# A change to a kernel

A Trainium2 kernel in raw Bass. Each change is traced through the code before it is run; then its result is given, and at the end why.

## The inputs

The reference program's inputs, by name, type and shape:

~~~text
x: float32 [10000, 768]
src: int32 [20000]
dst: int32 [20000]
L0_gnn_W0: float32 [768, 768]
L0_gnn_al0: float32 [12, 64]
L0_gnn_ar0: float32 [12, 64]
L0_gnn_b0: float32 [768]
L0_gnn_W1: float32 [768, 768]
L0_gnn_al1: float32 [12, 64]
L0_gnn_ar1: float32 [12, 64]
L0_gnn_b1: float32 [768]
L0_gnn_W2: float32 [768, 768]
L0_gnn_al2: float32 [1, 768]
L0_gnn_ar2: float32 [1, 768]
L0_gnn_b2: float32 [768]
L1_gnn_W1: float32 [1024, 768]
L1_gnn_att_src1: float32 [8, 128]
L1_gnn_att_dst1: float32 [8, 128]
L1_gnn_b1: float32 [1024]
L1_gnn_W2: float32 [768, 1024]
L1_gnn_att_src2: float32 [1, 768]
L1_gnn_att_dst2: float32 [1, 768]
L1_gnn_b2: float32 [768]
~~~

## The kernel

This version passes the check below. Parts that the changes do not touch are left out, as marked.

~~~python
from contextlib import ExitStack
import concourse.bass as bass
from concourse import mybir
ALU = mybir.AluOpType
ACT = mybir.ActivationFunctionType
F32 = mybir.dt.float32
I32 = mybir.dt.int32
AX = mybir.AxisListType.X
P = 128
NODES = 10000
TILES = (NODES + P - 1) // P
ROWS = TILES * P
EDGES = 20000
EC = (EDGES + P - 1) // P
EPAD = EC * P
D = 768
DW = 1024
SLOPE = 0.2
LN_EPS = 1e-5
FAR = 1 << 20
NONE = -2e30
FLOOR = -1e30
BUCKETS = 8
RING = 4
START, LEN, SELF, NODE, SRC = 0, 1, 2, 3, 4
ROW = 8
STEPS, FURTHER = TILES, 2 * TILES + 1
ZMAX = 1044
class Layer:
    def __init__(self, din, heads, dim, eps, residual):
        self.din, self.heads, self.dim = din, heads, dim
        self.out = heads * dim
        self.kc = din // P
        self.groups = 2 if self.out == D else 3
        self.width = -(-(self.out + 2 * heads) // (2 * self.groups)) * 2 * self.groups
        self.cols = self.width // self.groups
        self.eps, self.residual = eps, residual
LAYERS = [Layer(D, 12, 64, 1e-30, True), Layer(D, 12, 64, 1e-30, True), Layer(D, 1, 768, 1e-30, True),
          Layer(D, 8, 128, 1e-16, False), Layer(DW, 1, 768, 1e-16, False)]
AFTER = ["elu", "elu", "norm_x", "relu", "norm_y"]
class Tile:
    def __init__(self, t, par, use):
        self.t, self.par, self.use = t, par, use
    def ahead(self):
        return Tile(self.t + 1, 1 - self.par, self.use + self.par)
    def back(self, n):
        if (self.par + n) % 2 == self.par:
            return Tile(self.t - n, self.par, self.use - n // 2)
        if self.par == 1:
            return Tile(self.t - n, 0, self.use - (n - 1) // 2)
        return Tile(self.t - n, 1, self.use - (n + 1) // 2)
def tile_loop(eng, body, peel, tail=0):
    for t in range(peel):
        body(Tile(t, t % 2, t // 2))
    pairs = (TILES - peel - tail) // 2
    with eng.Fori(0, pairs) as i:
        for k in range(2):
            par = (peel + k) % 2
            body(Tile(i * 2 + (peel + k), par, i + (peel + k) // 2))
    for t in range(peel + 2 * pairs, TILES):
        body(Tile(t, t % 2, t // 2))
LAST = Tile(TILES - 1, (TILES - 1) % 2, (TILES - 1) // 2)
USES = [(TILES + 1) // 2, TILES // 2]
def gat_program(nc, x_tiles, x_rows, dst_ext, src_ext, edge_no, node_rows, ident_in, before_in,
                weights, lefts, rights, biases, out):
    with ExitStack() as ctx:
        def sb(name, shape, dt=F32):
            return ctx.enter_context(nc.sbuf_tensor(name, shape, dt))
        def sem(name):
            return ctx.enter_context(nc.semaphore(name))
        z_dram = [nc.dram_tensor(f"z{a}_rows", (ROWS, L.width), F32).ap() for a, L in enumerate(LAYERS)]
        y_dram = nc.dram_tensor("y_rows", (ROWS, D), F32).ap()
        node_tab = nc.dram_tensor("node_tab", (ROWS, ROW), I32).ap()
        place_tab = nc.dram_tensor("place_tab", (ROWS, ROW), I32).ap()
# ... lines 75 to 77 left out
        acc = sb("acc", [P, DW])
        prod = sb("prod", [P, 2, DW])
# ... lines 80 to 83 left out
        bias = sb("bias", [P, DW])
        resid = sb("resid", [P, 2, D])
        normed = sb("normed", [P, 2, D])
        ident = sb("ident", [P, P])
        before = sb("before", [P, P])
# ... lines 89 to 101 left out
        idx_tab = sb("idx_tab", [P, TILES, 4], I32)
        mask_tab = sb("mask_tab", [P, TILES, 2])
        len_tab = sb("len_tab", [P, TILES, 2])
        sched = sb("sched", [P, 3 * TILES + 3], I32)
        slots = sb("slots", [P, 4])
        gidx = sb("gidx", [P, 2, 4], I32)
        sidx = sb("sidx", [P, 2, 1], I32)
        yidx = sb("yidx", [P, 2, 1], I32)
# ... lines 110 to 122 left out
        w_s = sb("w_s", [P, 2, 12])
# ... lines 124 to 128 left out
        xslot = sb("xslot", [P, 2])
        xmask = sb("xmask", [P, 2])
        stats = sb("stats", [P, 2, 6])
        mean_var = sb("mean_var", [P, 2])
        rstd = sb("rstd", [P, 2])
        leftright = [own_nb[:, 0], own_nb[:, 1], extra, h, resid]
        onehot = normed[:, 0, 0:BUCKETS * TILES]
        running = normed[:, 1, 0:BUCKETS * TILES]
        zeros = acc[:, 0:EC]
        across = acc[:, 2 * P:7 * P]
        most = scans[:, 0:2, :].rearrange("p q c -> p (q c)")
# ... lines 140 to 145 left out
        zps = ctx.enter_context(nc.psum_tensor("zps", [P, 2, 3, 512], F32))
        tps = ctx.enter_context(nc.psum_tensor("tps", [P, 1024], F32))
# ... lines 148 to 151 left out
        x_in = [sem(f"x_in{i}") for i in range(2)]
        z0_out = [sem(f"z0_out{i}") for i in range(2)]
        bias_in = sem("bias_in")
        schain = sem("schain")
        wchain = sem("wchain")
        chain = sem("chain")
        xchain = sem("xchain")
# ... lines 159 to 162 left out
        achain = sem("achain")
# ... lines 164 to 190 left out
        acc_ready = sem("acc_ready")
        elu_ready = sem("elu_ready")
        rstd_ready = sem("rstd_ready")
        h_ready = sem("h_ready")
        normed_ready = sem("normed_ready")
# ... lines 196 to 202 left out
        def alone(eng):
            eng.sem_inc(waits_met, 1)
        def heads_of(ap, L):
            return ap.rearrange("p (h d) -> p h d", h=L.heads)
        def over_dim(ap, L):
            return ap.unsqueeze(2).to_broadcast([P, L.heads, L.dim])
        @block.sync
        def _(sp):
# ... lines 211 to 217 left out
            def load_weights(a):
                L = LAYERS[a]
                sp.dma_start(w_sb[a][:, :, 0:L.out], weights[a].rearrange("(c p) n -> p c n", p=P)).then_inc(w_in[a], 16)
                sp.dma_start(leftright[a][:, 0, 0:L.out], lefts[a].to_broadcast([P, L.out])).then_inc(w_in[a], 16)
                sp.dma_start(leftright[a][:, 1, 0:L.out], rights[a].to_broadcast([P, L.out])).then_inc(w_in[a], 16)
            def load_bias(a):
                L = LAYERS[a]
                sp.dma_start(bias[:, 0:L.out], biases[a].to_broadcast([P, L.out])).then_inc(bias_in, 16)
# ... lines 226 to 229 left out
            def store_z0(T):
                sp.wait_ge(z_ready, T.t + 1)
                sp.dma_start(z_dram[0].rearrange("(t p) n -> t p n", p=P)[bass.ds(T.t, 1)].rearrange("t p n -> (t p) n"),
                             zout[:, T.par, 0:LAYERS[0].width]).then_inc(z0_out[T.par], 16)
            def move(T):
                if not (isinstance(T.t, int) and T.t < 2):
                    sp.wait_ge(mm_done, T.t - 1)
                sp.dma_start(hT[:, T.par, 0:D], x_tiles[bass.ds(T.t, 1)].rearrange("t p n -> (t p) n")).then_inc(x_in[T.par], 16)
                if not (isinstance(T.t, int) and T.t < 2):
                    store_z0(T.back(2))
# ... lines 240 to 246 left out
        def _(pe):
            def products(a, T):
                L = LAYERS[a]
                for g in range(L.groups):
                    for c in range(L.kc):
                        mm = pe.matmul(zps[:, T.par, g, 0:L.cols], hT[:, T.par, c * P:(c + 1) * P],
                                       w_sb[a][:, c, g * L.cols:(g + 1) * L.cols],
                                       start=(c == 0), stop=(c == L.kc - 1))
                mm.then_inc(mm_done, 1)
            def first_layer(T):
                pe.wait_ge(x_in[T.par], (T.use + 1) * 16)
                if not (isinstance(T.t, int) and T.t < 2):
                    pe.wait_ge(z_ready, T.t - 1)
                products(0, T)
# ... lines 261 to 288 left out
            for a in range(1, 5):
                L = LAYERS[a]
                base = (a - 1) * TILES
                def turn_h(T):
                    pe.wait_ge(h_ready, T.t + base + 1)
                    if not (isinstance(T.t, int) and T.t + base == 0):
                        pe.wait_ge(hT_ready, T.t + base)
                    for c in range(L.kc):
                        src = normed if AFTER[a - 1] == "norm_x" else h
                        turn = pe.transpose(tps[:, c * P:(c + 1) * P], src[:, T.par, c * P:(c + 1) * P], ident[:])
                    turn.then_inc(turned, 1)
                def multiply(T):
                    pe.wait_ge(hT_ready, T.t + base + 1)
                    pe.wait_ge(z_ready, T.t + a * TILES - 1)
                    products(a, T)
                def step(T):
                    turn_h(T)
                    if not isinstance(T.t, int):
                        multiply(T.back(1))
# ... lines 308 to 310 left out
        def _(act):
            def take_z(a, T):
                L = LAYERS[a]
                act.wait_ge(mm_done, T.t + a * TILES + 1)
                act.activation(zout[:, T.par, 0:L.width].rearrange("p (g n) -> p g n", g=L.groups),
                               zps[:, T.par, 0:L.groups, 0:L.cols], ACT.Copy).then_inc(z_ready, 1)
            def first_layer(T):
                if not (isinstance(T.t, int) and T.t < 2):
                    act.wait_ge(z0_out[T.par], T.use * 16)
                take_z(0, T)
            tile_loop(act, first_layer, 3)
            act.wait_ge(tables_ready, 1)
            for a in range(5):
                L = LAYERS[a]
                base = a * TILES
                total = act.value_load(sched[0:1, STEPS + TILES:STEPS + TILES + 1], min_val=0, max_val=EDGES)
                step_base = total * a
                def weigh(T):
                    act.wait_ge(dif_ready, T.t + base + 1)
                    act.activation(p_s[:, T.par, :, 0:L.heads], dif[:, T.par, :, 0:L.heads], ACT.Exp).then_inc(exp_ready, 1)
                def weigh_extra(T):
                    n = act.value_load(sched[0:1, bass.ds(T.t, 1)], min_val=0, max_val=EDGES)
                    done = act.value_load(sched[0:1, bass.ds(T.t + STEPS, 1)], min_val=0, max_val=EDGES)
                    with act.If(n > 0):
                        with act.Fori(0, n) as j:
                            act.wait_ge(xdif_ready, step_base + done + j + 1)
                            act.activation(xp_s[:, :, 0:L.heads], xdif[:, :, 0:L.heads], ACT.Exp).then_inc(xexp_ready, 1)
                def finish(T):
                    if AFTER[a] == "elu":
                        elus = (a * TILES + T.t)
                        act.wait_ge(acc_ready, elus + 1)
                        act.activation(relus[:, 0:D], acc[:, 0:D], ACT.Relu, scale=-1.0).then_inc(achain, 1)
                        act.wait_ge(achain, elus + 1)
                        act.activation(expo[:, 0:D], relus[:, 0:D], ACT.Exp, scale=-1.0).then_inc(elu_ready, 1)
                    if AFTER[a].startswith("norm"):
                        norms = (TILES * (1 if a == 4 else 0)) + T.t
                        act.wait_ge(acc_ready, 2 * TILES + norms + 1)
                        act.activation(rstd[:, 0:1], mean_var[:, 1:2], ACT.Ln).then_inc(achain, 1)
                        act.wait_ge(achain, 2 * TILES + norms + 1)
                        act.activation(rstd[:, 1:2], rstd[:, 0:1], ACT.Exp, scale=-0.5).then_inc(rstd_ready, 1)
                def take_h(T):
                    M = LAYERS[a + 1]
                    act.wait_ge(turned, T.t + base + 1)
                    act.wait_ge(mm_done, T.t + (a + 1) * TILES - 1)
                    if AFTER[a] == "relu":
                        act.activation(hT[:, T.par, 0:M.din], tps[:, 0:M.din], ACT.Relu).then_inc(hT_ready, 1)
                    else:
                        act.activation(hT[:, T.par, 0:M.din], tps[:, 0:M.din], ACT.Copy,
                                       bias=-1.0 if AFTER[a] == "elu" else 0.0).then_inc(hT_ready, 1)
                def free_and_take_z(T, first_two):
                    if not first_two:
                        act.wait_ge(z_out[T.par], (USES[T.par] * a + T.use) * 16)
                    take_z(a + 1, T)
                def step(T):
                    weigh_extra(T)
                    finish(T)
                    if not (isinstance(T.t, int) and T.t == TILES - 1):
                        weigh(T.ahead())
                    if a < 4:
                        take_h(T)
                        if not (isinstance(T.t, int) and T.t < 2):
                            free_and_take_z(T.back(2), isinstance(T.t, int) and T.t < 4)
                weigh(Tile(0, 0, 0))
                tile_loop(act, step, 4, 1)
                if a < 4:
                    free_and_take_z(LAST.back(1), False)
                    free_and_take_z(LAST, False)
        @block.gpsimd
        def _(pool):
            def scatter(ncols, before_cols, table):
                def column(c, j):
                    pool.wait_ge(staged, c + before_cols + 1)
                    alone(pool)
                    pool.indirect_dma_start(
                        out=table, out_offset=bass.IndirectOffsetOnAxis(ap=stage[:, j, ROW:ROW + 1], axis=0),
                        in_=stage[:, j, 0:ROW], in_offset=None, bounds_check=ROWS - 1, oob_is_err=False,
                    ).then_inc(ring_out[j], 16)
# ... lines 388 to 402 left out
            def rows_of(table, target, index, signal):
                pool.indirect_dma_start(
                    out=target, out_offset=None, in_=table,
                    in_offset=bass.IndirectOffsetOnAxis(ap=index, axis=0),
                    bounds_check=ROWS - 1, oob_is_err=False).then_inc(signal, 16)
            def to_rows(table, source, index, signal):
                pool.indirect_dma_start(
                    out=table, out_offset=bass.IndirectOffsetOnAxis(ap=index, axis=0),
                    in_=source, in_offset=None, bounds_check=ROWS - 1, oob_is_err=False).then_inc(signal, 16)
            for a in range(5):
                L = LAYERS[a]
# ... lines 414 to 420 left out
                        pool.wait_ge(z_out[i], 16 * USES[i] * a)
                    if a == 4:
                        pool.wait_ge(y_out[i], 16 * USES[i])
                total = pool.value_load(sched[0:1, STEPS + TILES:STEPS + TILES + 1], min_val=0, max_val=EDGES)
                further = pool.value_load(sched[0:1, FURTHER + TILES:FURTHER + TILES + 1], min_val=0, max_val=EDGES)
                step_base, further_base = total * a, further * a
                def fetch(T):
                    if isinstance(T.t, int) and T.t < 2:
                        if a:
                            pool.wait_ge(rows_used, base)
                    else:
                        pool.wait_ge(rows_used, T.t + base - 1)
                        alone(pool)
                    pool.tensor_copy(gidx[:, T.par, :], idx_tab[:, bass.ds(T.t, 1), :].rearrange("p t k -> p (t k)")).then_inc(gcopied, 1)
                    pool.tensor_copy(glen[:], len_tab[:, bass.ds(T.t, 1), :].rearrange("p t k -> p (t k)")).then_inc(gcopied, 1)
                    pool.tensor_copy(gslot[:], slots[:, 2:4]).then_inc(gcopied, 1)
                    pool.wait_ge(gcopied, (T.t + base + 1) * 3)
                    alone(pool)
                    for k in range(2):
                        rows_of(z_dram[a], own_nb[:, T.par, k, 0:L.width], gidx[:, T.par, k:k + 1], gathered[T.par])
                    if norm:
                        rows_of(x_rows if a == 2 else y_dram, resid[:, T.par, :], gidx[:, T.par, 0:1], gathered[T.par])
                def fetch_extra(T):
                    n = pool.value_load(sched[0:1, bass.ds(T.t, 1)], min_val=0, max_val=EDGES)
                    done = pool.value_load(sched[0:1, bass.ds(T.t + STEPS, 1)], min_val=0, max_val=EDGES)
                    done_further = pool.value_load(sched[0:1, bass.ds(T.t + FURTHER, 1)], min_val=0, max_val=EDGES)
                    with pool.If(n > 0):
                        pool.wait_ge(extra_used, step_base + done + 1)
                        alone(pool)
                        for k in range(2):
                            rows_of(z_dram[a], extra[:, k, 0:L.width], gidx[:, T.par, 2 + k:3 + k], extra_in)
                    with pool.If(n > 1):
                        with pool.Fori(1, n) as j:
                            g = further_base + done_further + j - 1
                            pool.tensor_scalar(gfar[:], gslot[:], glen[:, 0:1], float(FAR), ALU.is_ge, ALU.mult).then_inc(gchain, 1)
                            pool.tensor_scalar(gedge_f[:], gslot[:], glen[:, 1:2], None, ALU.add).then_inc(gchain, 1)
                            pool.memset(gsrc[:], FAR).then_inc(gchain, 1)
                            pool.wait_ge(gchain, g * 6 + 3)
                            alone(pool)
                            pool.tensor_tensor(gedge_f[:], gedge_f[:], gfar[:], ALU.add).then_inc(gchain, 1)
                            pool.tensor_scalar(gslot[:], gslot[:], 2.0, None, ALU.add).then_inc(gchain, 1)
                            pool.wait_ge(gchain, g * 6 + 5)
                            alone(pool)
                            pool.tensor_copy(gedge[:], gedge_f[:]).then_inc(gchain, 1)
                            pool.wait_ge(gchain, g * 6 + 6)
                            alone(pool)
                            for k in range(2):
                                pool.indirect_dma_start(
                                    out=gsrc[:, k:k + 1], out_offset=None, in_=src_ext.rearrange("(n o) -> n o", o=1),
                                    in_offset=bass.IndirectOffsetOnAxis(ap=gedge[:, k:k + 1], axis=0),
                                    bounds_check=EDGES - 1, oob_is_err=False).then_inc(src_in, 16)
                            pool.wait_ge(src_in, g * 32 + 32)
                            alone(pool)
                            pool.wait_ge(extra_used, step_base + done + j + 1)
                            alone(pool)
                            for k in range(2):
                                rows_of(z_dram[a], extra[:, k, 0:L.width], gsrc[:, k:k + 1], extra_in)
                            pool.wait_ge(extra_in, (step_base + done + j) * 32 + 32)
                            alone(pool)
                def spread_z(T):
                    pool.wait_ge(z_ready, T.t + base + TILES + 1)
                    alone(pool)
                    pool.tensor_copy(sidx[:, T.par, :], idx_tab[:, bass.ds(T.t, 1), 0:1].rearrange("p t k -> p (t k)")).then_inc(scopied, 1)
                    pool.wait_ge(scopied, T.t + base + 1)
                    alone(pool)
                    to_rows(z_dram[a + 1], zout[:, T.par, 0:LAYERS[a + 1].width], sidx[:, T.par, :], z_out[T.par])
                def spread_y(T):
                    pool.wait_ge(normed_ready, T.t + norms + 1)
                    alone(pool)
                    pool.tensor_copy(yidx[:, T.par, :], idx_tab[:, bass.ds(T.t, 1), 0:1].rearrange("p t k -> p (t k)")).then_inc(ycopied, 1)
                    pool.wait_ge(ycopied, T.t + norms + 1)
                    alone(pool)
                    to_rows(y_dram if a == 2 else out, normed[:, T.par, :], yidx[:, T.par, :], y_out[T.par])
                def step(T):
                    fetch(T)
                    fetch_extra(T)
                    if norm and not (isinstance(T.t, int) and T.t < 1):
                        spread_y(T.back(1))
                    if a < 4 and not (isinstance(T.t, int) and T.t < 3):
                        spread_z(T.back(3))
                tile_loop(pool, step, 3)
                if norm:
                    spread_y(LAST)
                if a < 4:
                    for n in (2, 1, 0):
                        spread_z(LAST.back(n))
            for i in range(2):
                pool.wait_ge(y_out[i], 16 * 2 * USES[i])
        @block.vector
        def _(dve):
            chained = [0]
            def link(ins):
                ins.then_inc(chain, 1)
                chained[0] += 1
                dve.wait_ge(chain, chained[0])
# ... lines 516 to 518 left out
            link(dve.memset(carried[:], 0.0))
            for k in range(4):
                link(dve.memset(slots[:, k:k + 1], float(k + 1)))
            for a, L in enumerate(LAYERS):
                used = L.out + 2 * L.heads
                if used < L.width:
                    link(dve.memset(w_sb[a][:, :, used:L.width], 0.0))
# ... lines 526 to 561 left out
            def wlink(ins, at):
                ins.then_inc(wchain, 1)
                dve.wait_ge(wchain, at)
            def score_columns(a):
                L = LAYERS[a]
# ... lines 567 to 578 left out
                def column(c, j, turn):
                    if not (isinstance(turn, int) and turn == 0):
                        dve.wait_ge(ring_out[j], turn * 16)
                    dve.tensor_copy(stage[:, j, :], source[:, bass.ds(c, 1), :].rearrange("p t k -> p (t k)")).then_inc(staged, 1)
# ... lines 583 to 631 left out
            dve.wait_ge(lens_turned, 1)
            dve.tensor_reduce(most[0:TILES, 0:1], tps[0:TILES, 0:P], AX, ALU.max).then_inc(most_ready, 1)
            dve.wait_ge(most_turned, 1)
            link(dve.memset(sched[:], 0))
            link(dve.memset(most[0:1, :], 0.0))
            link(dve.tensor_copy(sched[0:1, 0:TILES], tps[0:1, 512:512 + TILES]))
            link(dve.tensor_scalar(sched[0:1, 0:TILES], sched[0:1, 0:TILES], 1, None, ALU.logical_shift_right))
            link(dve.tensor_copy(most[0:1, 0:TILES], sched[0:1, 0:TILES]))
            link(dve.tensor_tensor_scan(most[0:1, STEPS + 1:STEPS + 1 + TILES], one_row[0:1, 0:TILES], most[0:1, 0:TILES],
                                        0.0, ALU.mult, ALU.add))
# ... lines 642 to 649 left out
            for a in range(5):
                L = LAYERS[a]
                H = L.heads
                norm = AFTER[a].startswith("norm")
                base = a * TILES
                rows_a = 3 if norm else 2
                total = dve.value_load(sched[0:1, STEPS + TILES:STEPS + TILES + 1], min_val=0, max_val=EDGES)
                step_base = total * a
                per_tile = [0]
                dve.wait_ge(bias_in, 16 * (a + 1))
                def weighted(target, rows, weight, add):
                    if H == 1:
                        if add:
                            return [lambda: dve.scalar_tensor_tensor(target, rows, weight, target, ALU.mult, ALU.add)]
                        return [lambda: dve.tensor_scalar(target, rows, weight, None, ALU.mult)]
                    if not add:
                        return [lambda: dve.tensor_tensor(heads_of(target, L), heads_of(rows, L), over_dim(weight, L), ALU.mult)]
                    return [lambda: dve.tensor_tensor(heads_of(prod[:, 0, 0:L.out], L), heads_of(rows, L), over_dim(weight, L), ALU.mult),
                            lambda: dve.tensor_tensor(target, target, prod[:, 0, 0:L.out], ALU.add)]
                def pair(ap):
                    return ap.unsqueeze(1).to_broadcast([P, 2, H])
                total_ = acc[:, 0:L.out]
                def own_er(T):
                    return own_nb[:, T.par, 0, L.out + H:L.out + 2 * H]
                def linker(signal, start, here):
                    def link(ins):
                        ins.then_inc(signal, 1)
                        here[0] += 1
                        dve.wait_ge(signal, start + here[0])
                    return link
                def scores(T):
                    here = [0]
                    link = linker(schain, (T.t + base) * 4, here)
                    dve.wait_ge(gathered[T.par], (T.use * rows_a + (rows_before[T.par] + rows_a)) * 16)
                    rows = own_nb[:, T.par]
                    e = e_s[:, :, 0:H]
                    link(dve.tensor_tensor(e, rows[:, :, L.out:L.out + H], pair(own_er(T)), ALU.add))
                    link(dve.scalar_tensor_tensor(e, e, SLOPE, e, ALU.mult, ALU.max))
                    link(dve.tensor_tensor(e, e, mask_tab[:, bass.ds(T.t, 1), :].rearrange("p t k -> p (t k)").unsqueeze(2).to_broadcast([P, 2, H]), ALU.add))
                    link(dve.scalar_tensor_tensor(m_s[:, T.par, 0:H], e_s[:, 0, 0:H], FLOOR, e_s[:, 1, 0:H], ALU.max, ALU.max))
                    assert here[0] == 4
                    dve.tensor_tensor(dif[:, T.par, :, 0:H], e, pair(m_s[:, T.par, 0:H]), ALU.subtract).then_inc(dif_ready, 1)
                def sums(T, link):
                    rows = own_nb[:, T.par]
                    link(dve.tensor_copy(xslot[:], slots[:, 0:2]))
                    dve.wait_ge(exp_ready, T.t + base + 1)
                    p2 = p_s[:, T.par, :, 0:H]
                    link(dve.scalar_tensor_tensor(den[:, 0, 0:H], p2[:, 0, :], L.eps, p2[:, 1, :], ALU.add, ALU.add))
                    link(dve.reciprocal(rden[:, 0:H], den[:, 0, 0:H]))
                    link(dve.tensor_tensor(w_s[:, :, 0:H], p2, pair(rden[:, 0:H]), ALU.mult))
                    if L.residual:
                        link(dve.tensor_scalar(w_s[:, 0, 0:H], w_s[:, 0, 0:H], 1.0, None, ALU.add))
                    if H == 1:
                        link(dve.scalar_tensor_tensor(total_, rows[:, 0, 0:L.out], w_s[:, 0, 0:1], bias[:, 0:L.out], ALU.mult, ALU.add))
                        link(dve.scalar_tensor_tensor(total_, rows[:, 1, 0:L.out], w_s[:, 1, 0:1], total_, ALU.mult, ALU.add))
                    else:
                        link(dve.tensor_tensor(prod[:, :, 0:L.out].rearrange("p k (h d) -> p k h d", h=H),
                                               rows[:, :, 0:L.out].rearrange("p k (h d) -> p k h d", h=H),
                                               w_s[:, :, 0:H].unsqueeze(3).to_broadcast([P, 2, H, L.dim]), ALU.mult))
                        link(dve.tensor_tensor(total_, prod[:, 0, 0:L.out], prod[:, 1, 0:L.out], ALU.add))
                    n = dve.value_load(sched[0:1, bass.ds(T.t, 1)], min_val=0, max_val=EDGES)
                    done = dve.value_load(sched[0:1, bass.ds(T.t + STEPS, 1)], min_val=0, max_val=EDGES)
                    with dve.If(n > 0):
                        with dve.Fori(0, n) as j:
                            extra_step(T, done, j)
                X_LINKS = [23, 23, 21, 20, 20]
                def extra_step(T, done, j):
                    here = [0]
                    link = linker(xchain, total * sum(X_LINKS[:a]) + (done + j) * X_LINKS[a], here)
                    dve.wait_ge(extra_in, (step_base + done + j) * 32 + 32)
                    e = xe_s[:, :, 0:H]
                    m0, m1 = m_s[:, T.par, 0:H], xm_s[:, 0:H]
                    link(dve.tensor_scalar(xmask[:], xslot[:], len_tab[:, bass.ds(T.t, 1), 0:1].rearrange("p t k -> p (t k)"), NONE, ALU.is_ge, ALU.mult))
                    link(dve.tensor_scalar(xslot[:], xslot[:], 2.0, None, ALU.add))
                    link(dve.tensor_tensor(e, extra[:, :, L.out:L.out + H], pair(own_er(T)), ALU.add))
                    link(dve.scalar_tensor_tensor(e, e, SLOPE, e, ALU.mult, ALU.max))
                    link(dve.tensor_tensor(e, e, xmask[:].unsqueeze(2).to_broadcast([P, 2, H]), ALU.add))
                    link(dve.tensor_tensor(m1, xe_s[:, 0, 0:H], m0, ALU.max))
                    link(dve.tensor_tensor(m1, xe_s[:, 1, 0:H], m1, ALU.max))
                    link(dve.tensor_tensor(xdif[:, 0:2, 0:H], e, pair(m1), ALU.subtract))
                    dve.tensor_tensor(xdif[:, 2, 0:H], m0, m1, ALU.subtract).then_inc(xdif_ready, 1)
                    dve.wait_ge(xexp_ready, step_base + done + j + 1)
                    link(dve.tensor_copy(m0, m1))
                    link(dve.tensor_tensor(den[:, 1, 0:H], den[:, 0, 0:H], xp_s[:, 2, 0:H], ALU.mult))
                    link(dve.tensor_tensor(rden[:, 0:H], xp_s[:, 0, 0:H], xp_s[:, 1, 0:H], ALU.add))
                    link(dve.tensor_tensor(den[:, 0, 0:H], den[:, 1, 0:H], rden[:, 0:H], ALU.add))
                    link(dve.reciprocal(rden[:, 0:H], den[:, 0, 0:H]))
                    link(dve.tensor_tensor(xw_s[:, 2, 0:H], den[:, 1, 0:H], rden[:, 0:H], ALU.mult))
                    link(dve.tensor_tensor(xw_s[:, 0:2, 0:H], xp_s[:, 0:2, 0:H], pair(rden[:, 0:H]), ALU.mult))
                    for make in weighted(total_, total_, xw_s[:, 2, 0:H], False):
                        link(make())
                    for k in range(2):
                        for make in weighted(total_, extra[:, k, 0:L.out], xw_s[:, k, 0:H], True):
                            link(make())
                    if L.residual or H == 1:
                        link(dve.tensor_scalar(xw_s[:, 3, 0:H], xw_s[:, 2, 0:H], -1.0, 1.0, ALU.mult, ALU.add))
                    if L.residual:
                        for make in weighted(total_, own_nb[:, T.par, 0, 0:L.out], xw_s[:, 3, 0:H], True):
                            link(make())
                    if H == 1:
                        for make in weighted(total_, bias[:, 0:L.out], xw_s[:, 3, 0:H], True):
                            link(make())
                    dve.sem_inc(extra_used, 1)
                    assert here[0] == X_LINKS[a], (a, here)
                def settle(T, link):
                    v = total_
                    if norm:
                        link(dve.tensor_tensor(v, v, resid[:, T.par, :], ALU.add))
                    if AFTER[a] == "relu":
                        dve.wait_ge(turned, T.t + base - 1)
                        dve.tensor_tensor(h[:, T.par, 0:L.out], v, bias[:, 0:L.out], ALU.add).then_inc(h_ready, 1)
                        dve.wait_ge(h_ready, T.t + base + 1)
                    elif H > 1:
                        link(dve.tensor_tensor(v, v, bias[:, 0:L.out], ALU.add))
                    if norm:
                        for g in range(2):
                            link(dve.bn_stats(stats[:, g, :], v[:, g * (D // 2):(g + 1) * (D // 2)]))
                        alone(dve)
                        link(dve.bn_aggr(mean_var[:], stats[:].rearrange("p g s -> p (g s)")))
                        dve.tensor_scalar(mean_var[:, 1:2], mean_var[:, 1:2], LN_EPS, None, ALU.add).then_inc(acc_ready, 1)
                    if AFTER[a] == "elu":
                        dve.sem_inc(acc_ready, 1)
                    dve.sem_inc(rows_used, 1)
                def finish(T):
                    v = total_
                    norms = T.t + TILES * (1 if a == 4 else 0)
                    if AFTER[a] == "elu":
                        dve.wait_ge(elu_ready, T.t + base + 1)
                        if a > 0 or not (isinstance(T.t, int) and T.t < 2):
                            dve.wait_ge(turned, T.t + base - 1)
                        dve.scalar_tensor_tensor(h[:, T.par, 0:D], v, 0.0, expo[:, 0:D], ALU.max, ALU.add).then_inc(h_ready, 1)
                        dve.wait_ge(h_ready, T.t + base + 1)
                    if norm:
                        dve.wait_ge(rstd_ready, norms + 1)
                        if a == 2:
                            dve.wait_ge(turned, T.t + base - 1)
                            if not (isinstance(T.t, int) and T.t < 2):
                                dve.wait_ge(y_out[T.par], T.use * 16)
                        else:
                            dve.wait_ge(y_out[T.par], (T.use + USES[T.par]) * 16)
                        dve.tensor_scalar(normed[:, T.par, :], v, mean_var[:, 0:1], rstd[:, 1:2], ALU.subtract, ALU.mult).then_inc(normed_ready, 1)
                        dve.wait_ge(normed_ready, norms + 1)
                        if a == 2:
                            dve.sem_inc(h_ready, 1)
                def tile(T):
                    here = [0]
                    link = linker(chain, T.t * per_tile[0] + links_before, here)
                    sums(T, link)
                    settle(T, link)
                    if not (isinstance(T.t, int) and T.t == TILES - 1):
                        scores(T.ahead())
                    finish(T)
                    per_tile[0] = here[0]
                scores(Tile(0, 0, 0))
                tile_loop(dve, tile, 2, 1)
                links_before += TILES * per_tile[0]
                for i in range(2):
                    rows_before[i] += rows_a * USES[i]
def ring_uses(cols, j):
    return cols // RING + (1 if j < cols % RING else 0)
_WEIGHTS = ["L0_gnn_W0", "L0_gnn_W1", "L0_gnn_W2", "L1_gnn_W1", "L1_gnn_W2"]
_LEFTS = ["L0_gnn_al0", "L0_gnn_al1", "L0_gnn_al2", "L1_gnn_att_src1", "L1_gnn_att_src2"]
_RIGHTS = ["L0_gnn_ar0", "L0_gnn_ar1", "L0_gnn_ar2", "L1_gnn_att_dst1", "L1_gnn_att_dst2"]
_BIASES = ["L0_gnn_b0", "L0_gnn_b1", "L0_gnn_b2", "L1_gnn_b1", "L1_gnn_b2"]
def kernel(**inputs):
# ... lines 815 to 819 left out
    def give(name, a):
        a = np.ascontiguousarray(a)
        arrays["in_" + name] = a
        aps[name] = nc.dram_tensor("in_" + name, a.shape, mybir.dt.from_np(a.dtype), kind="ExternalInput").ap()
# ... lines 824 to 842 left out
    out = nc.dram_tensor("out_rows", (ROWS, D), F32, kind="ExternalOutput").ap()
# ... lines 844 to 849 left out
~~~

## The check

Each version is built for the chip and then run in the instruction-level simulator with its race detector on. The run must end, and the outputs must be finite and agree with the reference within bounds. A version can fail by a data race, a semaphore race, a deadlock, NaN or inf, wrong values, a read of memory that it has not written, or a refusal by the build. The simulator fills memory that was never written with NaN and refuses most reads of bytes that still belong to an earlier tile. The race detector takes semaphore waits and drains, with what follows from them, as order. Queue order serves between TensorE's matmuls and transposes, except in the row-tile case below; on another engine it does not order a compute instruction's write after an earlier compute instruction's read, whatever the distance. It also counts as data races, when nothing orders them, two engines on one PSUM bank and 32-partition quadrant, reads included; two matmuls from different row tiles of one tiling mode into one bank and quadrant; and two Pool instructions in which different Q7 cores both read or both write the same 16 partitions, the cores being counted from each operand's start partition. A wait on an engine's compute instruction covers its earlier compute instructions. Most reads of SBUF or PSUM bytes last written under another tensor's name are refused, padding included.

## Change 1, to the kernel above

~~~diff
--- before.py
+++ after.py
@@ -20,11 +20,13 @@
 FAR = 1 << 20
 NONE = -2e30
 FLOOR = -1e30
+RSQRT_BITS = 0x5F3759DF
 BUCKETS = 8
 RING = 4
 START, LEN, SELF, NODE, SRC = 0, 1, 2, 3, 4
 ROW = 8
 STEPS, FURTHER = TILES, 2 * TILES + 1
+STEPPED, FURTHERED, LINKED = 3 * TILES + 2, 3 * TILES + 3, 3 * TILES + 4
 ZMAX = 1044
 class Layer:
     def __init__(self, din, heads, dim, eps, residual):
@@ -44,6 +46,8 @@
     def ahead(self):
         return Tile(self.t + 1, 1 - self.par, self.use + self.par)
     def back(self, n):
+        if n == 0:
+            return self
         if (self.par + n) % 2 == self.par:
             return Tile(self.t - n, self.par, self.use - n // 2)
         if self.par == 1:
@@ -102,8 +106,8 @@
         idx_tab = sb("idx_tab", [P, TILES, 4], I32)
         mask_tab = sb("mask_tab", [P, TILES, 2])
         len_tab = sb("len_tab", [P, TILES, 2])
-        sched = sb("sched", [P, 3 * TILES + 3], I32)
-        slots = sb("slots", [P, 4])
+        sched = sb("sched", [P, 3 * TILES + 5], I32)
+        slots = sb("slots", [P, 5])
         gidx = sb("gidx", [P, 2, 4], I32)
         sidx = sb("sidx", [P, 2, 1], I32)
         yidx = sb("yidx", [P, 2, 1], I32)
@@ -129,8 +133,8 @@
         xslot = sb("xslot", [P, 2])
         xmask = sb("xmask", [P, 2])
         stats = sb("stats", [P, 2, 6])
-        mean_var = sb("mean_var", [P, 2])
-        rstd = sb("rstd", [P, 2])
+        mean_var = sb("mean_var", [P, 2, 2])
+        rstd = sb("rstd", [P, 2, 4], I32)
         leftright = [own_nb[:, 0], own_nb[:, 1], extra, h, resid]
         onehot = normed[:, 0, 0:BUCKETS * TILES]
         running = normed[:, 1, 0:BUCKETS * TILES]
@@ -152,6 +156,7 @@
         x_in = [sem(f"x_in{i}") for i in range(2)]
         z0_out = [sem(f"z0_out{i}") for i in range(2)]
         bias_in = sem("bias_in")
+        nchain = sem("nchain")
         schain = sem("schain")
         wchain = sem("wchain")
         chain = sem("chain")
@@ -322,16 +327,18 @@
             act.wait_ge(tables_ready, 1)
             for a in range(5):
                 L = LAYERS[a]
+                norm = AFTER[a].startswith("norm")
                 base = a * TILES
+                stepped = act.value_load(sched[0:1, STEPPED:STEPPED + 1], min_val=0, max_val=TILES)
                 total = act.value_load(sched[0:1, STEPS + TILES:STEPS + TILES + 1], min_val=0, max_val=EDGES)
                 step_base = total * a
                 def weigh(T):
                     act.wait_ge(dif_ready, T.t + base + 1)
                     act.activation(p_s[:, T.par, :, 0:L.heads], dif[:, T.par, :, 0:L.heads], ACT.Exp).then_inc(exp_ready, 1)
                 def weigh_extra(T):
-                    n = act.value_load(sched[0:1, bass.ds(T.t, 1)], min_val=0, max_val=EDGES)
-                    done = act.value_load(sched[0:1, bass.ds(T.t + STEPS, 1)], min_val=0, max_val=EDGES)
-                    with act.If(n > 0):
+                    with act.If(stepped > T.t):
+                        n = act.value_load(sched[0:1, bass.ds(T.t, 1)], min_val=1, max_val=EDGES)
+                        done = act.value_load(sched[0:1, bass.ds(T.t + STEPS, 1)], min_val=0, max_val=EDGES)
                         with act.Fori(0, n) as j:
                             act.wait_ge(xdif_ready, step_base + done + j + 1)
                             act.activation(xp_s[:, :, 0:L.heads], xdif[:, :, 0:L.heads], ACT.Exp).then_inc(xexp_ready, 1)
@@ -345,9 +352,20 @@
                     if AFTER[a].startswith("norm"):
                         norms = (TILES * (1 if a == 4 else 0)) + T.t
                         act.wait_ge(acc_ready, 2 * TILES + norms + 1)
-                        act.activation(rstd[:, 0:1], mean_var[:, 1:2], ACT.Ln).then_inc(achain, 1)
-                        act.wait_ge(achain, 2 * TILES + norms + 1)
-                        act.activation(rstd[:, 1:2], rstd[:, 0:1], ACT.Exp, scale=-0.5).then_inc(rstd_ready, 1)
+                        v = mean_var[:, T.par, 1:2]
+                        y, y2, vy2, c = (rstd[:, T.par, k:k + 1].bitcast(F32) for k in range(4))
+                        at = norms * 11 + 2 * TILES
+                        for k in range(3):
+                            steps = [lambda: act.activation(y2, y, ACT.Square),
+                                     lambda: act.activation(vy2, y2, ACT.Copy, scale=v),
+                                     lambda: act.activation(c, vy2, ACT.Identity, scale=-0.5, bias=slots[:, 4:5]),
+                                     lambda: act.activation(y, c, ACT.Copy, scale=y)]
+                            for m, make in enumerate(steps):
+                                if k == 2 and m == 3:
+                                    make().then_inc(rstd_ready, 1)
+                                else:
+                                    make().then_inc(achain, 1)
+                                    act.wait_ge(achain, at + (4 * k + m + 1))
                 def take_h(T):
                     M = LAYERS[a + 1]
                     act.wait_ge(turned, T.t + base + 1)
@@ -361,18 +379,26 @@
                     if not first_two:
                         act.wait_ge(z_out[T.par], (USES[T.par] * a + T.use) * 16)
                     take_z(a + 1, T)
+                late = 1 if norm else 0
                 def step(T):
                     weigh_extra(T)
-                    finish(T)
+                    if not norm:
+                        finish(T)
                     if not (isinstance(T.t, int) and T.t == TILES - 1):
                         weigh(T.ahead())
+                    if norm:
+                        finish(T)
                     if a < 4:
-                        take_h(T)
-                        if not (isinstance(T.t, int) and T.t < 2):
-                            free_and_take_z(T.back(2), isinstance(T.t, int) and T.t < 4)
+                        if not (isinstance(T.t, int) and T.t < late):
+                            take_h(T.back(late))
+                        if not (isinstance(T.t, int) and T.t < 2 + late):
+                            free_and_take_z(T.back(2 + late), isinstance(T.t, int) and T.t < 4 + late)
                 weigh(Tile(0, 0, 0))
-                tile_loop(act, step, 4, 1)
+                tile_loop(act, step, 5, 1)
                 if a < 4:
+                    if late:
+                        take_h(LAST)
+                        free_and_take_z(LAST.back(2), False)
                     free_and_take_z(LAST.back(1), False)
                     free_and_take_z(LAST, False)
         @block.gpsimd
@@ -421,6 +447,8 @@
                         pool.wait_ge(z_out[i], 16 * USES[i] * a)
                     if a == 4:
                         pool.wait_ge(y_out[i], 16 * USES[i])
+                stepped = pool.value_load(sched[0:1, STEPPED:STEPPED + 1], min_val=0, max_val=TILES)
+                furthered = pool.value_load(sched[0:1, FURTHERED:FURTHERED + 1], min_val=0, max_val=TILES)
                 total = pool.value_load(sched[0:1, STEPS + TILES:STEPS + TILES + 1], min_val=0, max_val=EDGES)
                 further = pool.value_load(sched[0:1, FURTHER + TILES:FURTHER + TILES + 1], min_val=0, max_val=EDGES)
                 step_base, further_base = total * a, further * a
@@ -441,15 +469,16 @@
                     if norm:
                         rows_of(x_rows if a == 2 else y_dram, resid[:, T.par, :], gidx[:, T.par, 0:1], gathered[T.par])
                 def fetch_extra(T):
-                    n = pool.value_load(sched[0:1, bass.ds(T.t, 1)], min_val=0, max_val=EDGES)
-                    done = pool.value_load(sched[0:1, bass.ds(T.t + STEPS, 1)], min_val=0, max_val=EDGES)
-                    done_further = pool.value_load(sched[0:1, bass.ds(T.t + FURTHER, 1)], min_val=0, max_val=EDGES)
-                    with pool.If(n > 0):
+                    with pool.If(stepped > T.t):
+                        done = pool.value_load(sched[0:1, bass.ds(T.t + STEPS, 1)], min_val=0, max_val=EDGES)
                         pool.wait_ge(extra_used, step_base + done + 1)
                         alone(pool)
                         for k in range(2):
                             rows_of(z_dram[a], extra[:, k, 0:L.width], gidx[:, T.par, 2 + k:3 + k], extra_in)
-                    with pool.If(n > 1):
+                    with pool.If(furthered > T.t):
+                        n = pool.value_load(sched[0:1, bass.ds(T.t, 1)], min_val=2, max_val=EDGES)
+                        done = pool.value_load(sched[0:1, bass.ds(T.t + STEPS, 1)], min_val=0, max_val=EDGES)
+                        done_further = pool.value_load(sched[0:1, bass.ds(T.t + FURTHER, 1)], min_val=0, max_val=EDGES)
                         with pool.Fori(1, n) as j:
                             g = further_base + done_further + j - 1
                             pool.tensor_scalar(gfar[:], gslot[:], glen[:, 0:1], float(FAR), ALU.is_ge, ALU.mult).then_inc(gchain, 1)
@@ -491,18 +520,20 @@
                     pool.wait_ge(ycopied, T.t + norms + 1)
                     alone(pool)
                     to_rows(y_dram if a == 2 else out, normed[:, T.par, :], yidx[:, T.par, :], y_out[T.par])
+                lag = 5 if norm else 4
                 def step(T):
                     fetch(T)
                     fetch_extra(T)
-                    if norm and not (isinstance(T.t, int) and T.t < 1):
-                        spread_y(T.back(1))
-                    if a < 4 and not (isinstance(T.t, int) and T.t < 3):
-                        spread_z(T.back(3))
-                tile_loop(pool, step, 3)
+                    if norm and not (isinstance(T.t, int) and T.t < 3):
+                        spread_y(T.back(3))
+                    if a < 4 and not (isinstance(T.t, int) and T.t < lag):
+                        spread_z(T.back(lag))
+                tile_loop(pool, step, 5)
                 if norm:
-                    spread_y(LAST)
+                    for n in (2, 1, 0):
+                        spread_y(LAST.back(n))
                 if a < 4:
-                    for n in (2, 1, 0):
+                    for n in range(lag - 1, -1, -1):
                         spread_z(LAST.back(n))
             for i in range(2):
                 pool.wait_ge(y_out[i], 16 * 2 * USES[i])
@@ -519,6 +550,7 @@
             link(dve.memset(carried[:], 0.0))
             for k in range(4):
                 link(dve.memset(slots[:, k:k + 1], float(k + 1)))
+            link(dve.memset(slots[:, 4:5], 1.5))
             for a, L in enumerate(LAYERS):
                 used = L.out + 2 * L.heads
                 if used < L.width:
@@ -635,6 +667,10 @@
             link(dve.memset(sched[:], 0))
             link(dve.memset(most[0:1, :], 0.0))
             link(dve.tensor_copy(sched[0:1, 0:TILES], tps[0:1, 512:512 + TILES]))
+            for least, place in ((1, LINKED), (2, STEPPED), (4, FURTHERED)):
+                link(dve.tensor_scalar(most[0:1, 0:TILES], tps[0:1, 512:512 + TILES], float(least), None, ALU.is_ge))
+                link(dve.tensor_reduce(most[0:1, place:place + 1], most[0:1, 0:TILES], AX, ALU.add))
+                link(dve.tensor_copy(sched[0:1, place:place + 1], most[0:1, place:place + 1]))
             link(dve.tensor_scalar(sched[0:1, 0:TILES], sched[0:1, 0:TILES], 1, None, ALU.logical_shift_right))
             link(dve.tensor_copy(most[0:1, 0:TILES], sched[0:1, 0:TILES]))
             link(dve.tensor_tensor_scan(most[0:1, STEPS + 1:STEPS + 1 + TILES], one_row[0:1, 0:TILES], most[0:1, 0:TILES],
@@ -653,6 +689,8 @@
                 norm = AFTER[a].startswith("norm")
                 base = a * TILES
                 rows_a = 3 if norm else 2
+                stepped = dve.value_load(sched[0:1, STEPPED:STEPPED + 1], min_val=0, max_val=TILES)
+                linked = dve.value_load(sched[0:1, LINKED:LINKED + 1], min_val=0, max_val=TILES)
                 total = dve.value_load(sched[0:1, STEPS + TILES:STEPS + TILES + 1], min_val=0, max_val=EDGES)
                 step_base = total * a
                 per_tile = [0]
@@ -668,7 +706,8 @@
                             lambda: dve.tensor_tensor(target, target, prod[:, 0, 0:L.out], ALU.add)]
                 def pair(ap):
                     return ap.unsqueeze(1).to_broadcast([P, 2, H])
-                total_ = acc[:, 0:L.out]
+                def total_of(T):
+                    return prod[:, T.par, 0:D] if norm else acc[:, 0:L.out]
                 def own_er(T):
                     return own_nb[:, T.par, 0, L.out + H:L.out + 2 * H]
                 def linker(signal, start, here):
@@ -690,6 +729,7 @@
                     assert here[0] == 4
                     dve.tensor_tensor(dif[:, T.par, :, 0:H], e, pair(m_s[:, T.par, 0:H]), ALU.subtract).then_inc(dif_ready, 1)
                 def sums(T, link):
+                    total_ = total_of(T)
                     rows = own_nb[:, T.par]
                     link(dve.tensor_copy(xslot[:], slots[:, 0:2]))
                     dve.wait_ge(exp_ready, T.t + base + 1)
@@ -701,20 +741,25 @@
                         link(dve.tensor_scalar(w_s[:, 0, 0:H], w_s[:, 0, 0:H], 1.0, None, ALU.add))
                     if H == 1:
                         link(dve.scalar_tensor_tensor(total_, rows[:, 0, 0:L.out], w_s[:, 0, 0:1], bias[:, 0:L.out], ALU.mult, ALU.add))
-                        link(dve.scalar_tensor_tensor(total_, rows[:, 1, 0:L.out], w_s[:, 1, 0:1], total_, ALU.mult, ALU.add))
+                        with dve.If(linked > T.t):
+                            dve.scalar_tensor_tensor(total_, rows[:, 1, 0:L.out], w_s[:, 1, 0:1], total_, ALU.mult, ALU.add).then_inc(nchain, 1)
+                        with dve.Else():
+                            dve.sem_inc(nchain, 1)
+                        dve.wait_ge(nchain, T.t + base + 1)
                     else:
                         link(dve.tensor_tensor(prod[:, :, 0:L.out].rearrange("p k (h d) -> p k h d", h=H),
                                                rows[:, :, 0:L.out].rearrange("p k (h d) -> p k h d", h=H),
                                                w_s[:, :, 0:H].unsqueeze(3).to_broadcast([P, 2, H, L.dim]), ALU.mult))
                         link(dve.tensor_tensor(total_, prod[:, 0, 0:L.out], prod[:, 1, 0:L.out], ALU.add))
-                    n = dve.value_load(sched[0:1, bass.ds(T.t, 1)], min_val=0, max_val=EDGES)
-                    done = dve.value_load(sched[0:1, bass.ds(T.t + STEPS, 1)], min_val=0, max_val=EDGES)
-                    with dve.If(n > 0):
+                    with dve.If(stepped > T.t):
+                        n = dve.value_load(sched[0:1, bass.ds(T.t, 1)], min_val=1, max_val=EDGES)
+                        done = dve.value_load(sched[0:1, bass.ds(T.t + STEPS, 1)], min_val=0, max_val=EDGES)
                         with dve.Fori(0, n) as j:
                             extra_step(T, done, j)
                 X_LINKS = [23, 23, 21, 20, 20]
                 def extra_step(T, done, j):
                     here = [0]
+                    total_ = total_of(T)
                     link = linker(xchain, total * sum(X_LINKS[:a]) + (done + j) * X_LINKS[a], here)
                     dve.wait_ge(extra_in, (step_base + done + j) * 32 + 32)
                     e = xe_s[:, :, 0:H]
@@ -752,7 +797,7 @@
                     dve.sem_inc(extra_used, 1)
                     assert here[0] == X_LINKS[a], (a, here)
                 def settle(T, link):
-                    v = total_
+                    v = total_of(T)
                     if norm:
                         link(dve.tensor_tensor(v, v, resid[:, T.par, :], ALU.add))
                     if AFTER[a] == "relu":
@@ -765,13 +810,16 @@
                         for g in range(2):
                             link(dve.bn_stats(stats[:, g, :], v[:, g * (D // 2):(g + 1) * (D // 2)]))
                         alone(dve)
-                        link(dve.bn_aggr(mean_var[:], stats[:].rearrange("p g s -> p (g s)")))
-                        dve.tensor_scalar(mean_var[:, 1:2], mean_var[:, 1:2], LN_EPS, None, ALU.add).then_inc(acc_ready, 1)
+                        mv, guess = mean_var[:, T.par, :], rstd[:, T.par, 0:1]
+                        link(dve.bn_aggr(mv, stats[:].rearrange("p g s -> p (g s)")))
+                        link(dve.tensor_scalar(mv[:, 1:2], mv[:, 1:2], LN_EPS, None, ALU.add))
+                        link(dve.tensor_scalar(guess, mv[:, 1:2].bitcast(I32), 1, None, ALU.logical_shift_right))
+                        dve.tensor_scalar(guess, guess, -1.0, float(RSQRT_BITS), ALU.mult, ALU.add).then_inc(acc_ready, 1)
                     if AFTER[a] == "elu":
                         dve.sem_inc(acc_ready, 1)
                     dve.sem_inc(rows_used, 1)
                 def finish(T):
-                    v = total_
+                    v = total_of(T)
                     norms = T.t + TILES * (1 if a == 4 else 0)
                     if AFTER[a] == "elu":
                         dve.wait_ge(elu_ready, T.t + base + 1)
@@ -787,7 +835,7 @@
                                 dve.wait_ge(y_out[T.par], T.use * 16)
                         else:
                             dve.wait_ge(y_out[T.par], (T.use + USES[T.par]) * 16)
-                        dve.tensor_scalar(normed[:, T.par, :], v, mean_var[:, 0:1], rstd[:, 1:2], ALU.subtract, ALU.mult).then_inc(normed_ready, 1)
+                        dve.tensor_scalar(normed[:, T.par, :], v, mean_var[:, T.par, 0:1], rstd[:, T.par, 0:1].bitcast(F32), ALU.subtract, ALU.mult).then_inc(normed_ready, 1)
                         dve.wait_ge(normed_ready, norms + 1)
                         if a == 2:
                             dve.sem_inc(h_ready, 1)
@@ -798,10 +846,15 @@
                     settle(T, link)
                     if not (isinstance(T.t, int) and T.t == TILES - 1):
                         scores(T.ahead())
-                    finish(T)
+                    if not norm:
+                        finish(T)
+                    elif not (isinstance(T.t, int) and T.t == 0):
+                        finish(T.back(1))
                     per_tile[0] = here[0]
                 scores(Tile(0, 0, 0))
-                tile_loop(dve, tile, 2, 1)
+                tile_loop(dve, tile, 4, 1)
+                if norm:
+                    finish(LAST)
                 links_before += TILES * per_tile[0]
                 for i in range(2):
                     rows_before[i] += rows_a * USES[i]
~~~

### Trace

**Step 1. The hunks in order.**
- Constants: `RSQRT_BITS`; `STEPPED, FURTHERED, LINKED` = 239, 240, 241 (TILES = 79).
- `back(0)` returns the tile itself.
- `sched` grows to 242 columns and `slots` to 5.
- `mean_var` and `rstd` become two-parity; `rstd` is now int32 with four words per parity.
- New semaphore `nchain`.
- ACT: loads `stepped`, moves the `n` and `done` loads into an `If`, and replaces Ln/Exp by three Newton rounds on `achain`. Norm layers finish after `weigh` and run `take_h`/`take_z` one tile later, with peel 5.
- Pool: `stepped` and `furthered` guard the extra fetches; `spread_y` lags 3, `spread_z` lags 4 or 5; peel 5.
- DVE: memset of `slots[:, 4:5]`; three thresholds counted into `most` and `sched`; `total_of(T)` is a parity of `prod` in norm layers; the second one-head product is conditional, signalled on `nchain`; the guess is computed in `settle`; norm `finish` lags one tile; peel 4, with `finish(LAST)` after the loop.

**Step 2. Parity arithmetic.** `back(0)` gave the same values before. With peel 5 the first dynamic tile is t=5, par 1, use i+2. `back(3)` takes the `par == 1` arm: t=2, par 0, use 1, correct. `back(5)` gives t=0, use 0. At t=6, use i+3, `back(3)` gives t=3, par 1, use 1. ACT has (79-5-1)//2 = 36 pairs covering 5 to 76, then 77 and 78 as ints. Pool has 37 pairs covering 5 to 78. In the norm case `t < 4 + late` marks t=3,4, whose `back(3)` are tiles 0 and 1. The indices hold.

**Step 3. The counts in `sched`.** Are the new words written before they are read? `memset(sched[:], 0)` and `memset(most[0:1, :], 0.0)` come first. Each threshold is then compared, reduced to `most[0:1, place]` and copied to `sched[0:1, place]`, all linked. The following shift touches columns 0 to 78 only. `n = max >> 1`, so n>0 equals max>=2 and n>1 equals max>=4, matching the thresholds. A prefix test `stepped > T.t` also needs tile maxima that do not rise. That sorting, the width of `scans` and the rest of the table code are left out.

**Step 4. Layers 0 and 1 under the new lag.** Can the later `spread_z` starve ACT? At step T, ACT takes z of T-2 and waits for `z_out` of T-4. Pool issues that in its step T, after `fetch(T)` and `fetch_extra(T)`. `fetch(T)` needs `rows_used` through T-2. The extras of T need `weigh_extra(T)`, the first thing in ACT's step T. Pool's `spread_z(T-4)` needs `z_ready` of T-4, given in ACT step T-2. DVE's `scores(T+1)` needs Pool step T+1, which follows that spread. For T=4: ACT takes z of tile 2 and waits on tile 0's store; Pool's int step 4 issues `spread_z(0)`. No cycle. At the end ACT waits for stores of 75 and 76 to take 77 and 78; Pool has issued 74 in step 78 and the tail issues 75, 76, 77, 78. Layers 0 and 1 can therefore finish.

**Step 5. The conditional product.** In `sums`, under `if H == 1`:

`dve.scalar_tensor_tensor(...).then_inc(nchain, 1)` or, in `Else`, `dve.sem_inc(nchain, 1)`; then `dve.wait_ge(nchain, T.t + base + 1)`.

Do the increments reach that value? One branch runs, so each pass adds exactly 1. `base = a * TILES`. The heads are 12, 12, 1, 8, 1, so only a=2 and a=4 enter this branch.

- a=0, all tiles: `H == 1` is false; `nchain` stays 0.
- a=1, all tiles: the same, `nchain` stays 0.
- a=2, T=0: base = 158. One increment gives `nchain` = 1; the wait asks for 0 + 158 + 1 = 159.

Could something else supply the other 158? `nchain` is declared once and incremented only in those two branches; the diff adds no other use, and an unchanged left-out line could not name a semaphore new in this diff. Could the formula be right for another count in the same code? `dif_ready` and `exp_ready` use `base` because `scores` and `weigh` run in every layer; this branch does not. DVE itself is the only producer and sits at the wait, so the value stays 1.

For comparison, a middle trip such as a=2, T=40 would have 41 increments against 199, and T=78 would have 79 against 237. At a=4 the first pass would have 80 against 317. No trip of any layer satisfies the wait.

**Step 6. What stops with it.** DVE at tile 0 of layer 2 has done `scores(0)` but never `settle(0)`, so `rows_used` stays at 158. ACT's `weigh(Tile(1, ...))` waits for `dif_ready` 160 and gets 159. Pool can fetch tiles 0 and 1, then waits at `T.t + base - 1` = 159 for tile 2. PE waits for `h_ready` of tile 0. Every engine ends blocked or dependent on DVE, and nothing can release it.

**Step 7. The norm pipeline, were the wait met.** DVE tile T runs `finish(T-1)`, which needs `rstd_ready` from ACT step T-1 and `y_out` of T-3, issued in Pool step T. Pool step T needs only `sums(T)` and earlier work. ACT's `take_h(T-1)` needs `turned` from `finish(T-1)`, and `take_z(T-3)` needs the store of T-5, also Pool step T. No second cycle appears. `prod[:, T.par, 0:D]` is rewritten by tile T+2, after `finish(T)` in tile T+1; with one head, `weighted` uses no `prod` scratch.

**Step 8. Newton operands.** `slots[:, 4:5]` is set to 1.5 and linked before the tables. `y` is first written by `settle` as the guess, before `acc_ready`; `y2`, `vy2` and `c` are each written before being read. `achain` adds 11 per tile: waits 1 to 11, with the twelfth operation signalling `rstd_ready`; the start `norms * 11 + 2 * TILES` continues the two elu layers' 158. This counter matches its producers. The scales `v` and `y` and the bias are `[P, 1]` SBUF operands, which the Trainium skill's page "ScalarE: Activation LUTs" allows as per-partition pointers. The guess is int32 passed through fp32 arithmetic, approximate but only a seed. It is reached after the stuck wait anyway.

**Step 9. Weighing.** The `nchain` wait is unreachable on every schedule and for every input: 1 against 159 at the first tile of layer 2. Nothing printed in the first two layers shows an earlier race or bad read, and every new operand looks legal for its engine. The remaining doubt is an unseen width or builder check. The forecast is a hang in layer 2, with DVE waiting on its own counter.

Verdict before the run: it deadlocks (chance of passing: 2 in 100).

### Result

The version deadlocked.

~~~text
DeadlockException: Deadlock detected!
simulate(): machine quiescent with 6 timeline(s) still parked — deadlock:
  Core 0: DVE waits for an instruction of its own.
  The program has branches, so an instruction said to be still to come may never run.
  Core 0: DVE is stuck at I-13013 (CompareAndBranch, just before kernel.py:755): nchain (Sem113) is 1 and must be >= 159. DVE I-13189 (TensorScalarPtr, kernel.py:745) would add 1, but comes 80 instructions after this wait, on the same engine; 25 more instructions would add to it.
  Core 0: ACT is stuck at I-1754 (Activation, kernel.py:344): xdif_ready (Sem149) is 48 and must be >= 49. DVE I-13088 (TensorTensor, kernel.py:775) would add 1, but comes 26 instructions after I-13013, where DVE is stuck; 20 more instructions would add to it.
  Core 0: PE is stuck at I-464 (EventSemaphore, just before kernel.py:303): h_ready (Sem157) is 158 and must be >= 159. DVE I-13360 (EventSemaphore, just before kernel.py:734) would add 1, but comes 158 instructions after I-13013, where DVE is stuck; 13 more instructions would add to it.
  Core 0: SP is stuck at I-134 (DMACopy, kernel.py:230): rows_used (Sem146) is 158 and must be >= 237. DVE I-13163 (EventSemaphore, just before kernel.py:725) would add 1, but comes 66 instructions after I-13013, where DVE is stuck; 20 more instructions would add to it.
  ... the rest is left out
~~~

## Trying a fix

Step 5 found this fault: DVE holds `nchain` at 1 against `base + 1` = 159, and the ACT, PE and SP lines all name DVE increments behind that wait. Counting only one-head tiles, as `norms` does, cures layers 2 and 4.

~~~diff
--- before.py
+++ after.py
@@ -746,5 +746,5 @@
                         with dve.Else():
                             dve.sem_inc(nchain, 1)
-                        dve.wait_ge(nchain, T.t + base + 1)
+                        dve.wait_ge(nchain, T.t + TILES * (1 if a == 4 else 0) + 1)
                     else:
                         link(dve.tensor_tensor(prod[:, :, 0:L.out].rearrange("p k (h d) -> p k h d", h=H),
~~~

Layer 2 now asks for 1 to 79 and layer 4 for 80 to 158, exactly what one increment per one-head tile supplies, and each wait still covers the conditional product. The risk is what the hang hid: the Newton rounds, the late norm finish and the longer lags of both spreads in the norm layers now run. Their counts, parities and buffer reuse agree on the printed lines, so a pass is likely. Chance of passing: 86 in 100.

The patched version passed the check.

The run confirms the cause and shows no second fault behind the hang: both norm layers ran to the end and agreed with the reference, on this input and not on a chip. The patch cures the fault by correcting the count. It adds no order and gives up nothing of the change. The printed code shows no other wait on `nchain`, so no other place needs mending.

## Why change 1 failed

The rule that decides is plain counting: a wait for at least a count is met only if its producers can raise the semaphore that far without passing the wait themselves. It comes from the code's arithmetic, and the message confirms it. Before the change, the second product went through `link`, whose counter grows by one with each increment it attaches, so the wait could not ask for more than had been issued.

A chip would hang too: the Trainium skill's page "Debugging Trainium Hangs" lists unsatisfiable semaphore waits among the causes (not run on a chip).

The trace in hindsight. Step 5 decided it, with exactly the reported values.

Step 6 is false where it says "ACT's `weigh(Tile(1, ...))` waits for `dif_ready` 160 and gets 159". ACT is stuck earlier in the same step, in `weigh_extra`, with `xdif_ready` at 48 and 49 wanted. Its claim that Pool waits at 159 for tile 2 does not hold either. An `xdif_ready` of 48 after two layers means 24 extra steps a layer, and ACT's wait shows that tile 0 has at least one. So `fetch_extra` of tile 0 or of tile 1 already asks for an `extra_used` that needs tile 0's first extra step in layer 2, which DVE never reaches. This is inferred, since Pool's line in the message and the first increment of `extra_used` are left out. Its figure for `rows_used` (158) and PE's wait for `h_ready` of tile 0 hold; the message shows 159 wanted there.

The first run settles that layers 0 and 1 finish. It did not reach the norm `finish` of steps 7 and 8; the patched version ran it through both norm layers and passed, which bears out their reading for this input. Step 3 rested in part on left-out table code, as it says.

To carry over. When a new semaphore is incremented only under a layer condition, count its increments over the layers that take that branch and compare them with the wait's base at the first trip. A base borrowed from a counter that runs in every layer asks for too much once an earlier layer has skipped that branch.
